# A change to a kernel

A Trainium2 kernel in raw Bass. Each change is traced through the code before it is run; then its result is given, and at the end why.

## The inputs

From the reference program:

~~~python
kernel_name = 'mk_prb_d1_jaxref_r8_ec47f4'
_drawn_inputs = setup_inputs
def setup_inputs(seed: int=0):
    np.random.seed(seed)
    _w = jnp.asarray
    def _L0_attn_setup():
        import jax, jax.numpy as jnp
        import numpy as np
        import math
        N_HEADS = 16
        def _rope_cache(seq_len, head_dim, dtype):
            half = head_dim // 2
            inv_freq = 1.0 / 10000.0 ** (jnp.arange(half, dtype=jnp.float32) / half)
            t = jnp.arange(seq_len, dtype=jnp.float32)
            freqs = jnp.einsum('t,f->tf', t, inv_freq)
            cos = jnp.repeat(jnp.cos(freqs), 2, axis=-1).astype(dtype)
            sin = jnp.repeat(jnp.sin(freqs), 2, axis=-1).astype(dtype)
            return (cos, sin)
        def _rotate_half(x):
            x1 = x[..., ::2]
            x2 = x[..., 1::2]
            return jnp.stack((-x2, x1), axis=-1).reshape(x.shape)
        key = jax.random.key(seed)
        ks = jax.random.split(key, 5)
        B, T, D = (2, 256, 256)
        s = 1.0 / math.sqrt(D)
        return {'x': jax.random.normal(ks[0], (B, T, D), dtype=jnp.float32), 'Wq': jax.random.normal(ks[1], (D, D), dtype=jnp.float32) * s, 'Wk': jax.random.normal(ks[2], (D, D), dtype=jnp.float32) * s, 'Wv': jax.random.normal(ks[3], (D, D), dtype=jnp.float32) * s, 'Wo': jax.random.normal(ks[4], (D, D), dtype=jnp.float32) * s}
    _L0_attn_in = _L0_attn_setup()
    def _L0_ffn_setup():
        import jax, jax.numpy as jnp
        import numpy as np
        BF16 = jnp.bfloat16
        E4M3 = jnp.float8_e4m3fn
        FEATURES = 256
        HIDDEN = 1024
        B, S = (4, 256)
        def _qdot(x, w, out_dtype=BF16):
            return jnp.dot(x.astype(E4M3), w.astype(E4M3), preferred_element_type=out_dtype)
        key = jax.random.key(seed)
        k1, k2, k3 = jax.random.split(key, 3)
        x = jax.random.normal(k1, (B, S, FEATURES), dtype=BF16)
        w_gating = jax.random.normal(k2, (2, FEATURES, HIDDEN), dtype=jnp.float32) / np.sqrt(FEATURES)
        w_linear = jax.random.normal(k3, (HIDDEN, FEATURES), dtype=jnp.float32) / np.sqrt(HIDDEN)
        return {'x': x, 'w_gating': w_gating, 'w_linear': w_linear}
    _L0_ffn_in = _L0_ffn_setup()
    _d = {'L0_attn_x': _L0_attn_in['x'], 'L0_attn_Wq': _L0_attn_in['Wq'], 'L0_attn_Wk': _L0_attn_in['Wk'], 'L0_attn_Wv': _L0_attn_in['Wv'], 'L0_attn_Wo': _L0_attn_in['Wo'], 'L0_ffn_w_gating': _L0_ffn_in['w_gating'], 'L0_ffn_w_linear': _L0_ffn_in['w_linear']}
    _x0 = _d['L0_attn_x']
    _d['L0_attn_x'] = jax.random.normal(jax.random.fold_in(jax.random.key(seed), 1), (4, 512, 256), dtype=_x0.dtype)
    del _x0
    return _d
def setup_inputs(seed=0):
    import zlib
    import numpy as np
    out = dict(_drawn_inputs(seed))
    spreads = {}
    factors = {}
    for name, (base, spread) in spreads.items():
        noise = np.random.default_rng([zlib.crc32(name.encode()), seed]).standard_normal(out[name].shape)
        drawn = base * np.exp(spread * noise) if base else spread * noise
        out[name] = jnp.asarray(drawn.astype(out[name].dtype))
    for name, factor in factors.items():
        out[name] = (out[name] * factor).astype(out[name].dtype)
    return out
~~~

## The kernel

This version passes the check below. Parts that the changes do not touch are left out, as marked.

~~~python
from contextlib import ExitStack
import numpy as np
import concourse.bass as bass
from concourse import mybir
ALU = mybir.AluOpType
ACT = mybir.ActivationFunctionType
AX = mybir.AxisListType
F32, F32R, BF16 = mybir.dt.float32, mybir.dt.float32r, mybir.dt.bfloat16
FP8, U16, U32 = mybir.dt.float8e4, mybir.dt.uint16, mybir.dt.uint32
P = 128
B, T, D = 4, 512, 256
H, HD = 16, 16
F = 1024
TT = T // P
C = D // P
FM = F // P
HG = 4
G = H // HG
MROW = 4 * HD
SCALE = HD ** -0.5
EPS = 1e-5
NEG = -1e30
ROUND = 1.5 * 2.0 ** 20
TINY = 2.0 ** -6
ROUND_B = 1.5 * 2.0 ** 4
UNITS = [(3, h, 1) for h in range(4)] + [(2, h, 1) for h in range(4)] + [(1, 0, 2), (1, 2, 2), (0, 0, 4)]
NU = len(UNITS)
TILE_UNITS = ((3, 4), (2, 8), (1, 10), (0, 11))
EARLY = 2 * (TT - 1)
TAIL_UNITS = (range(3, 5), range(5, 7), range(7, 8), range(8, NU))
PARTS = ((0, 0), (0, 1), (1, 0))
def width(tile):
    return P * (tile + 1)
def build(nc, x, wq, wk, wv, wo, w_gating, w_linear, rope, out):
    with ExitStack() as ctx:
        def sb(name, shape, dt=F32, at=ctx):
            return at.enter_context(nc.sbuf_tensor(name, shape, dt))
        def sem(name):
            return ctx.enter_context(nc.semaphore(name))
        q_scr = nc.dram_tensor("q_scr", [B, C, 8, 2, HD, T], F32, kind="Internal").ap()
        k_scr = nc.dram_tensor("k_scr", [B, C, 8, 3, HD, T], F32, kind="Internal").ap()
        res = sb("res", [P, B * TT, D])
# ... lines 43 to 51 left out
        q_st, k_st = [sb("q_st0", [P, HG, T], F32R)], [sb("k_st0", [P, HG, T], F32R)]
        with ExitStack() as prep:
            w_gu = [sb(f"w_raw_gu{n}", [P, C, F], at=prep) for n in range(2)]
            w_dn = sb("w_raw_dn", [P, FM, D], at=prep)
# ... lines 56 to 71 left out
        denom = [sb(f"denom{n}", [P, TT, HG]) for n in range(2)]
        with ExitStack() as pa:
            act8 = sb("act8", [P, FM, T], BF16, at=pa)
            xn = sb("xn", [P, TT, D], at=pa)
# ... lines 76 to 86 left out
            summed = [sb(f"summed{n}", [P, 2, T], BF16, at=pa) for n in range(2)]
        with ExitStack() as pb:
            attn = sb("attn", [P, C, TT, P], at=pb)
            attn_t = [sb(f"attn_t_{part}", [P, C, TT, P], F32R, at=pb) for part in "hl"]
# ... lines 91 to 93 left out
        def ps(name, shape):
            return ctx.enter_context(nc.psum_tensor(name, shape, F32))
# ... lines 96 to 100 left out
        DOWN_BANK = (0, 1, 7, 2)
        LAST_DOWN_BANK = (3, 4, 5, 6)
        W_BANK = (0, 1, 2, 7)
        s_x0, s_x, s_w = sem("x0_loaded"), sem("x_loaded"), [sem(f"w_loaded{n}") for n in range(4)]
# ... lines 105 to 111 left out
        s_stat0, s_stat, s_rstd, s_lnp = sem("ln_sums"), sem("ln_stats"), sem("rstd_ready"), sem("ln_pool_step")
# ... lines 113 to 124 left out
        s_s1, s_s1r = sem("s1_done"), sem("s1_reduced")
        s_mh, s_m = sem("max_hi_ready"), sem("max_parts_ready")
        s_mt, s_mte = sem("max_turned"), sem("max_turned_copied")
        s_s2, s_exp, s_sel = sem("s2_done"), sem("exp_done"), sem("probs_masked")
        s_vz, s_vs = sem("v_stack_set"), sem("v_stack_ready")
        s_pv, s_pve = sem("pv_done"), sem("pv_copied")
        s_ot, s_den, s_norm = sem("pv_turned"), sem("denominator_ready"), sem("attn_ready")
        s_atl = sem("attn_t_lo_ready")
        s_at, s_ate, s_y, s_ye, s_out = (sem("attn_turned"), sem("attn_t_hi_ready"), sem("wo_done"),
                                         sem("y_ready"), sem("out_stored"))
        s_held = sem("held")
        def hold(engine):
            engine.sem_inc(s_held, 1)
        def w_chunk(n):
            return w_gu[n // 2][:, n % 2, :] if n < 4 else w_dn[:, 4 * (n - 4):4 * (n - 3), :].rearrange(
                "p m d -> p (m d)")
        def w8_chunk(n):
            return w_gu8[:, n // 2, n % 2, :] if n < 4 else w_dn8[:, 4 * (n - 4):4 * (n - 3), :].rearrange(
                "p m d -> p (m d)")
        out_t = out.rearrange("b (t p) d -> b p t d", p=P)
        block = ctx.enter_context(nc.Block())
        def offloaded(j, k):
            return isinstance(j, int) and j == B - 1 and k > 1
        def s1_bank(n, u):
            return 7 if isinstance(n, int) and n == 0 and u < EARLY else u % 3
        @block.sync
        def _(sp):
            for s, credit in ((s_qkt, 2), (s_down, TT), (s_prod, 2), (s_a8, 1), (s_a8v, 1), (s_pst, 1),
                              (s_qk, 2), (s_lo, 1), (s_res, 3), (s_scr, 160), (s_s1r, 3), (s_exp, 3),
                              (s_pv, 1), (s_norm, 1), (s_ye, 2)):
                sp.sem_inc(s, credit)
            xr = x.rearrange("b (t p) d -> p (b t) d", p=P)
            sp.dma_start(res[:, 0:TT, :], xr[:, 0:TT, :]).then_inc(s_x0, 16)
            def load_w(n, w):
                sp.dma_start(w_raw[:, C * n:C * n + C, :],
                             w.rearrange("(c p) i -> p c i", p=P)).then_inc(s_w[n], 16)
            sp.dma_start(w_gu[0][:, 0, :], w_gating[0, 0:P]).then_inc(s_gu[0], 16)
            for n, w in enumerate((wq, wk, wv)):
                load_w(n, w)
            sp.dma_start(w_gu[0][:, 1, :], w_gating[0, P:2 * P]).then_inc(s_gu[1], 16)
            sp.dma_start(w_gu[1][:], w_gating[1].rearrange("(c p) f -> p c f", p=P)).then_inc(s_gu[2], 16)
            sp.dma_start(rope_sb[:], rope).then_inc(s_rope, 16)
            load_w(3, wo)
            sp.dma_start(w_dn[:], w_linear.rearrange("(m p) d -> p m d", p=P)).then_inc(s_dn, 16)
            for b in range(1, B):
                sp.dma_start(res[:, b * TT:(b + 1) * TT, :], xr[:, b * TT:(b + 1) * TT, :]).then_inc(s_x, 16)
                sp.wait_ge(s_x, 16 * b)
# ... lines 172 to 181 left out
            def store_parts(i):
                sp.wait_ge(s_hi, TT * i + TT)
                hold(sp)
                sp.wait_ge(s_lo, TT * i + TT + 1)
                hold(sp)
                b = bass.ds(i, 1)
                for c in range(C):
                    for n in range(2):
                        sp.dma_start(q_scr[b, c, :, n], hl[:, n, c, :].bitcast(F32)).then_inc(s_scr, 16)
                    for n in range(3):
                        sp.dma_start(k_scr[b, c, :, n], hl[:, n % 2, C + c, :].bitcast(F32)).then_inc(s_scr, 16)
                sp.wait_ge(s_scr, 160 * i + 320)
                hold(sp)
            def load_stacks(i, g):
                hold(sp)
                c, h0 = g // 2, HG * (g % 2)
                b = bass.ds(i, 1)
                src_q = q_scr[b, c, h0:h0 + HG].rearrange("b h a d t -> (b a d) h t")
                src_k = k_scr[b, c, h0:h0 + HG].rearrange("b h a d t -> (b a d) h t")
                for n in range(2):
                    sp.dma_start(q_st[g][32 * n:32 * n + 32].bitcast(F32), src_q).then_inc(s_stk[g], 16)
                    sp.dma_start(k_st[g][32 * n:32 * n + 32].bitcast(F32),
                                 src_k[HD * n:HD * n + 32]).then_inc(s_stk[g], 16)
                sp.dma_start(q_st[g][MROW:MROW + 2].bitcast(F32),
                             q_st[g][MROW + 2:MROW + 4].bitcast(F32)).then_inc(s_stk[g], 16)
            def store_max(n, g):
                sp.wait_ge(s_mte, n + 1)
                hold(sp)
                for a in range(2):
                    row = q_st[g][MROW + a:MROW + a + 1].bitcast(F32).rearrange("r h (t q) -> r (h t) q", t=TT)
                    sp.dma_start(row, m_t[16 * a:16 * a + 16, :].bitcast(F32)).then_inc(s_ml[g], 16)
            def store_y(i):
                sp.wait_ge(s_ye, 2 * i + 4)
                hold(sp)
                sp.dma_start(out_t[bass.ds(i, 1)].rearrange("b p t d -> (b p) t d"),
                             res[:, bass.ds(TT * i, TT), :]).then_inc(s_out, 16)
            with sp.Fori(0, B - 2) as i:
                store_parts(i)
            for g in range(G):
                load_stacks(0, g)
            store_parts(B - 2)
            store_parts(B - 1)
            store_max(0, 0)
            store_max(1, 1)
            def step(i, g, last=False):
                n = G * i + g
                if not last:
                    sp.wait_ge(s_s2, NU * n + NU + 1)
                    load_stacks(i + 1, g)
                if not (last and g >= 2):
                    store_max(n + 2, (g + 2) % G)
            with sp.Fori(0, B - 1) as i:
                for g in range(G):
                    step(i, g)
                store_y(i)
            for g in range(G):
                step(B - 1, g, last=True)
            store_y(B - 1)
            sp.wait_ge(s_out, 16 * B)
        @block.gpsimd
        def _(pool):
            pool.memset(half[:], -0.5).then_inc(s_lnp, 1)
            pool.memset(shift[:], -TINY * ROUND).then_inc(s_relu, 1)
            pool.memset(ident[:], 0.0).then_inc(s_cpool, 1)
            pool.memset(mask_b[:], 0.0).then_inc(s_cpool, 1)
            pool.wait_ge(s_cpool, 2)
            pool.affine_select(ident[:], ident[:], [[-1, P]], ALU.not_equal, 1.0,
                               base=0, channel_multiplier=1).then_inc(s_cpool, 1)
            pool.affine_select(mask_b[:], mask_b[:], [[-1, P]], ALU.is_ge, NEG,
                               base=0, channel_multiplier=1).then_inc(s_const, 1)
            pool.wait_ge(s_cpool, 3)
            pool.tensor_copy(ident_b[:], ident[:]).then_inc(s_const, 1)
            def rstds(j):
                pool.wait_ge(s_stat, TT * j + TT)
                hold(pool)
                pool.tensor_scalar(rstd[:], mean_var[:, :, 1], EPS, None, ALU.add).then_inc(s_lnp, 1)
                pool.wait_ge(s_lnp, j + 2)
                hold(pool)
                pool.tensor_tensor(rstd[:], rstd[:], half[:], ALU.pow).then_inc(s_rstd, 1)
                if not isinstance(j, int):
                    pool.wait_ge(s_rstd, j + 1)
                    hold(pool)
                    pool.tensor_tensor(offset[:], mean_var[:, :, 0], rstd[:], ALU.mult).then_inc(s_off, 1)
                    pool.wait_ge(s_off, 2 * j - 1)
                    hold(pool)
                    pool.tensor_scalar(offset[:], offset[:], -1.0, None, ALU.mult).then_inc(s_off, 1)
            pool.wait_ge(s_const, 2)
            pool.memset(q_st[0][MROW:P].bitcast(F32), 0.0).then_inc(s_low, 1)
            pool.memset(k_st[0][MROW:P].bitcast(F32), 0.0).then_inc(s_low, 1)
            pool.wait_ge(s_low, 2)
            rstds(0)
            pool.wait_ge(s_rstd, 1)
            pool.memset(k_st[0][MROW:MROW + 2].bitcast(F32), 1.0).then_inc(s_low, 1)
            pool.wait_ge(s_low, 3)
            for n in range(2):
                pool.memset(v_st[n][:], 0.0).then_inc(s_vz, 1)
            pool.wait_ge(s_vz, 2)
            for n in range(2):
                pool.memset(v_st[n][:, :, :, HD:HD + 1], 1.0).then_inc(s_vz, 1)
            pool.wait_ge(s_vz, 4)
            def w_round(n):
                pool.wait_ge(s_wsum, n + 1)
                pool.tensor_tensor(w8_chunk(n), w_chunk(n), w_big[:, n % 2, :], ALU.subtract).then_inc(s_w8[n], 1)
            def add_qk(j, k):
                pool.wait_ge(s_rot, TT * j + k + 1)
                pool.wait_ge(s_qkt, TT * j + k + 1)
                pool.tensor_tensor(qk[k % 2][:], rot1[k % 2][:], rot2[k % 2][:], ALU.add).then_inc(s_qk, 1)
            def body(i, last=False):
                for k in range(TT):
                    if k + 1 < TT:
                        add_qk(i, k + 1)
                        if k == 0 and not last:
                            rstds(i + 1)
                    if offloaded(i, k):
                        pool.wait_ge(s_pst, 3 * (TT * i + k) + 3)
                        pool.tensor_tensor(summed[k % 2][:], prod[:], big[k % 2][:], ALU.add).then_inc(s_pst, 1)
                    if k + 1 < TT or offloaded(i, k):
                        pool.wait_ge(s_pst, 3 * (TT * i + k) + 4)
                        pool.wait_ge(s_down, TT * i + TT)
                        pool.tensor_tensor(act8[:, 2 * k:2 * k + 2, :], summed[k % 2][:], big[k % 2][:],
                                           ALU.subtract).then_inc(s_a8 if k + 1 < TT else s_a8v, 1)
                if not last:
                    add_qk(i + 1, 0)
            for n in range(3):
                w_round(n)
            add_qk(0, 0)
            for n in range(4, 6):
                w_round(n)
            with pool.Fori(0, B - 1) as i:
                body(i)
            body(B - 1, last=True)
            def load_v(i, g):
                src = v_all[:, bass.ds(C * i + g // 2, 1), :, 64 * (g % 2):64 * (g % 2) + 64]
                pool.tensor_copy(v_st[g % 2][:, :, :, 0:HD],
                                 src.rearrange("p o t (h d) -> p (o t) h d", h=HG)).then_inc(s_vs, 1)
            def select(n, g, tile, upto):
                pool.wait_ge(s_exp, NU * n + upto + 3)
                hold(pool)
                diag = probs[g % 2][tile][:, :, 0:P]
                pool.affine_select(diag, diag, [[0, HG], [1, P]], ALU.is_ge, 0.0,
                                   base=0, channel_multiplier=-1).then_inc(s_sel, 1)
            pool.wait_ge(s_ve, TT * B)
            load_v(0, 0)
            for tile, upto in TILE_UNITS:
                select(0, 0, tile, upto)
            def step(i, g, last=False):
                n = G * i + g
                if not (last and g == G - 1):
                    pool.wait_ge(s_pv, n + 1)
                    load_v(i + (g + 1) // G, (g + 1) % G)
                    for tile, upto in TILE_UNITS:
                        select(n + 1, g + 1, tile, upto)
            with pool.Fori(0, B - 1) as i:
                for g in range(G):
                    step(i, g)
            for g in range(G):
                step(B - 1, g, last=True)
        @block.scalar
        def _(act):
            def w_constant(n):
                act.wait_ge(s_wmag, n + 1)
                if n >= 2:
                    act.wait_ge(s_w8[n - 2], 1)
                act.activation(w_big[:, n % 2, :], w_mag[:, n % 2, :], ACT.Relu, bias=shift[:],
                               scale=ROUND).then_inc(s_relu, 1)
                act.wait_ge(s_relu, n + 2)
                act.activation(w_big[:, n % 2, :], w_big[:, n % 2, :], ACT.Copy,
                               bias=TINY * ROUND).then_inc(s_wbig, 1)
            def turned_w(n):
                act.wait_ge(s_wt, n + 1)
                dst = w_qkv[0][:, :, n * D:(n + 1) * D] if n < 3 else w_o[0][:]
                act.copy(dst, bank[W_BANK[n]].rearrange("p (c o) -> p c o", c=C)).then_inc(s_wh, 1)
            def turned_xn(j):
                act.wait_ge(s_xt, j + 1)
                for c in range(C):
                    act.copy(xn_t[0][:, c], pair_g[:, c]).then_inc(s_xh, 1)
            def eight_bits(j):
                for c in range(C):
                    act.wait_ge(s_xl, C * j + c + 1)
                    hold(act)
                    act.activation(xn_8[:, c], pair_g[:, c], ACT.Copy, saturate=False).then_inc(s_x8, 1)
                act.wait_ge(s_x8, C * j + C)
                hold(act)
                act.copy(xn_t8[:], xn_8[:]).then_inc(s_xb, 1)
            def copy_v(j, k):
                act.wait_ge(s_qkv, TT * j + k + 1)
                act.copy(v_all[:, bass.ds(C * j, C), k, :],
                         bank[1][:, 0:D].rearrange("p (c f) -> p c f", c=C)).then_inc(s_ve, 1)
            def gelu(j, k):
                act.wait_ge(s_ga, TT * j + k + 1)
                act.wait_ge(s_prod, TT * j + k + 1)
                act.activation(gate[k % 2][:], pair_g[:], ACT.Gelu_apprx_tanh).then_inc(s_gel, 1)
                act.wait_ge(s_up, TT * j + k + 1)
                act.copy(up[k % 2][:], pair_u[:]).then_inc(s_upc, 1)
# ... lines 376 to 390 left out
            def layernorm(j):
                act.wait_ge(s_off, 2 * j)
                hold(act)
                for k in range(TT):
                    act.activation(xn[:, k:k + 1, :], res[:, bass.ds(TT * j + k, 1), :], ACT.Identity,
                                   bias=offset[:, k:k + 1], scale=rstd[:, k:k + 1]).then_inc(s_xn, 1)
            def body(i, last=False):
                def hi(k):
                    act.wait_ge(s_qkt, TT * i + k + 3)
                    act.wait_ge(s_scr, 160 * i + 160)
                    act.copy(hl[:, 0, :, k * P:(k + 1) * P],
                             bank[2].rearrange("p (c t) -> p c t", c=4)).then_inc(s_hi, 1)
                for k in range(TT):
                    if k > 0:
                        gelu(i, k)
                    if k == 2 and not last:
                        layernorm(i + 1)
                    if k + 1 < TT:
                        copy_v(i, k + 1)
                    elif not last:
                        turned_xn(i + 1)
                    hi(k)
                if not last:
                    eight_bits(i + 1)
                    copy_v(i + 1, 0)
                    gelu(i + 1, 0)
            with act.Fori(0, B - 1) as i:
                body(i)
            body(B - 1, last=True)
            def turned_max(n):
                act.wait_ge(s_mt, n + 1)
                act.copy(m_t[:], bank[7][0:2 * HG * TT, 0:P]).then_inc(s_mte, 1)
            turned_max(0)
            def turned_attn(i, c):
                act.wait_ge(s_at, C * i + c + 1)
                act.copy(attn_t[0][:, c], bank[7].rearrange("p (t q) -> p t q", t=TT)).then_inc(s_ate, 1)
            def copy_pv(n):
                act.wait_ge(s_pv, n + 2)
                act.copy(pv_sb[:], bank[6][:]).then_inc(s_pve, 1)
            def step(i, g, first=False, last=False):
                n = G * i + g
                final = last and g == G - 1
                out_step = g == G - 1 and not first
                if final:
                    turned_attn(i, 0)
                else:
                    for u, (tile, h, nh) in enumerate(UNITS):
                        act.wait_ge(s_s2, NU * (n + 1) + u + 1)
                        w = width(tile)
                        act.activation(probs[(g + 1) % 2][tile][:, h:h + nh, :],
                                       bank[3 + u % 3][:, 0:nh * w].rearrange("p (h q) -> p h q", h=nh),
                                       ACT.Exp, scale=SCALE).then_inc(s_exp, 1)
                        if u == 2 and not (last and g >= 2):
                            turned_max(n + 2)
                        if u == 5 and out_step:
                            turned_attn(i, 0)
                        if u == 5 and not first:
                            copy_pv(n)
                        if u == 9 and out_step:
                            turned_attn(i, 1)
                if final:
                    copy_pv(n)
                    turned_attn(i, 1)
            step(-1, G - 1, first=True)
            with act.Fori(0, B - 1) as i:
                for g in range(G):
                    step(i, g)
            for g in range(G):
                step(B - 1, g, last=True)
        @block.vector
        def _(dve):
            def layer_stats(j):
                if isinstance(j, int):
                    dve.wait_ge(s_x0, 16)
                else:
                    dve.wait_ge(s_x, 16 * j)
                for k in range(TT):
                    dve.bn_stats(stats[:, k:k + 1, :], res[:, bass.ds(TT * j + k, 1), :]).then_inc(s_stat0, 1)
                dve.wait_ge(s_stat0, TT * j + TT)
                hold(dve)
                for k in range(TT):
                    dve.bn_aggr(mean_var[:, k, :], stats[:, k, :]).then_inc(s_stat, 1)
            def layernorm_first():
                dve.wait_ge(s_rstd, 1)
                for k in range(TT):
                    dve.tensor_scalar(xn[:, k, :], res[:, k, :], mean_var[:, k, 0:1], rstd[:, k:k + 1],
                                      ALU.subtract, ALU.mult).then_inc(s_xn, 1)
            def turned_xn(j):
                for c in range(C):
                    dve.wait_ge(s_xh, C * j + c + 1)
                    dve.tensor_tensor(xn_t[1][:, c], pair_g[:, c], xn_t[0][:, c].bitcast(F32),
                                      ALU.subtract).then_inc(s_xl, 1)
            def turned_w(n):
                dve.wait_ge(s_wh, n + 1)
                k = slice(n * D, (n + 1) * D) if n < 3 else slice(0, D)
                hi, lo = w_qkv if n < 3 else w_o
                dve.tensor_tensor(lo[:, :, k], bank[W_BANK[n]].rearrange("p (c o) -> p c o", c=C),
                                  hi[:, :, k].bitcast(F32), ALU.subtract).then_inc(s_wl, 1)
            def w_magnitude(n):
                dve.wait_ge(s_gu[min(n, 2)] if n < 4 else s_dn, 16)
                if n >= 2:
                    dve.wait_ge(s_wbig, n - 1)
                dve.tensor_scalar(w_mag[:, n % 2, :].bitcast(U32), w_chunk(n).bitcast(U32), 0x7F800000, None,
                                  ALU.bitwise_and).then_inc(s_wmag, 1)
            def w_sum(n):
                dve.wait_ge(s_wbig, n + 1)
                dve.tensor_tensor(w_chunk(n), w_chunk(n), w_big[:, n % 2, :], ALU.add).then_inc(s_wsum, 1)
# ... lines 498 to 515 left out
            def rope_part(k, lo, n):
                return rope_sb[:, k, lo:lo + n].unsqueeze(1).broadcast_to([P, 2 * H, n])
            def rotary(j, k):
                dve.wait_ge(s_qkv, TT * j + k + 1)
                dve.wait_ge(s_qk, TT * j + k + 1)
                src = bank[0].rearrange("p (h d) -> p h d", h=2 * H)
                pairs = bank[0].rearrange("p (h e o) -> p h e o", h=2 * H, o=2)
                r2 = rot2[k % 2][:].rearrange("p (h e o) -> p h e o", h=2 * H, o=2)
                dve.tensor_tensor(rot1[k % 2][:].rearrange("p (h d) -> p h d", h=2 * H), src,
                                  rope_part(k, 0, HD), ALU.mult)
                dve.tensor_tensor(r2[:, :, :, 0], pairs[:, :, :, 1], rope_part(k, 16, 8), ALU.mult)
                dve.tensor_tensor(r2[:, :, :, 1], pairs[:, :, :, 0], rope_part(k, 24, 8),
                                  ALU.mult).then_inc(s_rot, 1)
            def add_down(i, k, banks=DOWN_BANK):
                dve.wait_ge(s_down, TT * i + k + 5)
                t = bass.ds(TT * i + k, 1)
                dve.tensor_tensor(res[:, t, :], bank[banks[k]][:, 0:D].unsqueeze(1), res[:, t, :],
                                  ALU.add).then_inc(s_res, 1)
            def reduce_max(n, g, units):
                for u in units:
                    tile, h, nh = UNITS[u]
                    w = width(tile)
                    dve.wait_ge(s_s1, NU * n + u + 1)
                    dve.tensor_reduce(m_neg[g % 2][:, h:h + nh, tile],
                                      bank[s1_bank(n, u)][:, 0:nh * w].rearrange("p (h k) -> p h k", h=nh),
                                      AX.X, ALU.max, negate=True).then_inc(s_s1r, 1)
                if units[-1] < NU - 1:
                    return
                dve.wait_ge(s_s1r, NU * n + NU + 3)
                if not isinstance(n, int) or n >= 2:
                    dve.wait_ge(s_mt, n - 1)
                parts = m_parts[g % 2]
                dve.tensor_copy(parts[:, 0], m_neg[g % 2][:]).then_inc(s_mh, 1)
                dve.wait_ge(s_mh, n + 1)
                dve.tensor_tensor(parts[:, 1], m_neg[g % 2][:], parts[:, 0].bitcast(F32),
                                  ALU.subtract).then_inc(s_m, 1)
            def product(j, k, between=lambda: None):
                o, step = k % 2, 3 * (TT * j + k)
                dve.wait_ge(s_upc, TT * j + k + 1)
                dve.wait_ge(s_gel, TT * j + k + 1)
                dve.wait_ge(s_pst, step + 1)
                dve.tensor_tensor(prod[:], up[o][:], gate[o][:], ALU.mult).then_inc(s_prod, 1)
                dve.wait_ge(s_prod, TT * j + k + 3)
                if k != 1:
                    dve.wait_ge(s_a8, 3 * j + max(1, k))
                else:
                    dve.wait_ge(s_a8v, j + 1)
                dve.tensor_scalar(big[o][:].bitcast(U16), prod[:].bitcast(U16), 0x7F80, None,
                                  ALU.bitwise_and).then_inc(s_pst, 1)
                between()
                dve.wait_ge(s_pst, step + 2)
                dve.tensor_scalar(big[o][:], big[o][:], TINY, ROUND_B, ALU.max, ALU.mult).then_inc(s_pst, 1)
                dve.wait_ge(s_pst, step + 3)
                if offloaded(j, k):
                    return
                dve.tensor_tensor(summed[o][:], prod[:], big[o][:], ALU.add).then_inc(s_pst, 1)
                if k + 1 == TT:
                    dve.wait_ge(s_pst, step + 4)
                    dve.wait_ge(s_down, TT * j + TT)
                    dve.tensor_tensor(act8[:, 2 * k:2 * k + 2, :], summed[o][:], big[o][:],
                                      ALU.subtract).then_inc(s_a8v, 1)
            def body(i, last=False):
                def lo(k):
                    dve.wait_ge(s_hi, TT * i + k + 1)
                    dve.tensor_tensor(hl[:, 1, :, k * P:(k + 1) * P],
                                      bank[2].rearrange("p (c t) -> p c t", c=4),
                                      hl[:, 0, :, k * P:(k + 1) * P].bitcast(F32),
                                      ALU.subtract).then_inc(s_lo, 1)
                for k in range(TT):
                    if last and k > 0:
                        reduce_max(0, 0, [2 * k - 1])
                    if k + 1 < TT:
                        rotary(i, k + 1)
                        if last:
                            reduce_max(0, 0, [2 * k])
                    elif not last:
                        turned_xn(i + 1)
                    if k == 0 and not last:
                        layer_stats(i + 1)
                    if 0 < k < TT - 1:
                        product(i, k, lambda k=k: lo(k))
                    elif k:
                        product(i, k)
                        lo(k)
                    else:
                        lo(k)
                if last:
                    reduce_max(0, 0, range(EARLY, NU))
                    reduce_max(1, 1, range(3))
                    for k, units in enumerate(TAIL_UNITS):
                        add_down(i, k, LAST_DOWN_BANK)
                        reduce_max(1, 1, units)
                else:
                    rotary(i + 1, 0)
                    add_down(i, 0)
                    add_down(i, 1)
                    product(i + 1, 0)
                    add_down(i, 2)
                    add_down(i, 3)
            rotary(0, 0)
            w_sum(4)
            turned_w(3)
            w_sum(5)
            product(0, 0)
            with dve.Fori(0, B - 1) as i:
                body(i)
            body(B - 1, last=True)
            def normalise(n, g):
                dve.wait_ge(s_ot, n + 1)
                src = bank[6].rearrange("p (t h e) -> p t h e", t=TT, h=HG)
                dve.reciprocal(denom[g % 2][:], src[:, :, :, HD]).then_inc(s_den, 1)
                dve.wait_ge(s_den, n + 1)
                c, o = g // 2, 64 * (g % 2)
                dve.tensor_tensor(attn[:, c, :, o:o + 64].rearrange("p t (h d) -> p t h d", h=HG),
                                  src[:, :, :, 0:HD],
                                  denom[g % 2][:].unsqueeze(3).broadcast_to([P, TT, HG, HD]),
                                  ALU.mult).then_inc(s_norm, 1)
            def turned_attn(i, c):
                dve.wait_ge(s_ate, C * i + c + 1)
                dve.tensor_tensor(attn_t[1][:, c], bank[7].rearrange("p (t q) -> p t q", t=TT),
                                  attn_t[0][:, c].bitcast(F32), ALU.subtract).then_inc(s_atl, 1)
            def add_attention(i, banks):
                for n in range(2):
                    dve.wait_ge(s_y, 2 * i + n + 1)
                    t = bass.ds(TT * i + 2 * n, 2)
                    dve.tensor_tensor(res[:, t, :], bank[banks[n]].rearrange("p (t d) -> p t d", t=2),
                                      res[:, t, :], ALU.add).then_inc(s_ye, 1)
            def step(i, g, first=False, last=False):
                n = G * i + g
                more = not (last and g > 0)
                out_step = g == G - 1 and not first
                before = 8 if out_step else 9
                if more:
                    reduce_max(n + 3, g + 3, range(6))
                if out_step:
                    turned_attn(i, 0)
                if more:
                    reduce_max(n + 3, g + 3, range(6, before))
                if not first:
                    normalise(n, g)
                if more:
                    reduce_max(n + 3, g + 3, range(before, 10))
                if out_step:
                    turned_attn(i, 1)
                if more:
                    reduce_max(n + 3, g + 3, range(10, NU))
                if out_step:
                    add_attention(i, (0, 1) if last else (6, 7))
            step(-1, G - 1, first=True)
            with dve.Fori(0, B - 1) as i:
                for g in range(G):
                    step(i, g)
            for g in range(G):
                step(B - 1, g, last=True)
        @block.tensor
        def _(pe):
            pe.wait_ge(s_cpool, 3)
            pe.wait_ge(s_const, 2)
            def turn_w(n):
                pe.wait_ge(s_w[n], 16)
                for c in range(C):
                    for o in range(C):
                        last = pe.transpose(bank[W_BANK[n]][:, c * D + o * P:c * D + (o + 1) * P],
                                            w_raw[:, C * n + o, c * P:(c + 1) * P], ident[:])
                last.then_inc(s_wt, 1)
            def turn_xn(j):
                for k in range(TT):
                    pe.wait_ge(s_xn, TT * j + k + 1)
                    for c in range(C):
                        last = pe.transpose(pair_g[:, c, k * P:(k + 1) * P], xn[:, k, c * P:(c + 1) * P],
                                            ident[:])
                last.then_inc(s_xt, 1)
            def qkv(j, k):
                if k == 0:
                    pe.wait_ge(s_xl, C * j + C)
                if k or not isinstance(j, int):
                    pe.wait_ge(s_rot, TT * j + k)
                    pe.wait_ge(s_ve, TT * j + k)
                if k == 1:
                    pe.wait_ge(s_res, TT * j + 1)
                for c in range(C):
                    for n, (a, b) in enumerate(PARTS):
                        flags = {"start": c + n == 0, "stop": c + n == C + 1}
                        tokens = xn_t[a][:, c, k * P:(k + 1) * P]
                        pe.matmul(bank[0][:], tokens, w_qkv[b][:, c, 0:2 * D], **flags)
                        last = pe.matmul(bank[1][:, 0:D], tokens, w_qkv[b][:, c, 2 * D:3 * D], **flags)
                last.then_inc(s_qkv, 1)
            def s1(n, g, units, mask_first=False):
                for u in units:
                    tile, h, nh = UNITS[u]
                    w = width(tile)
                    if s1_bank(n, u) == 7:
                        pe.wait_ge(s_s1r, u + 3)
                    else:
                        pe.wait_ge(s_s1r, NU * n + u + (2 if u < 2 else 1))
                    b = bank[s1_bank(n, u)]
                    diag = b[:, 0:nh * w].rearrange("p (h k) -> p h k", h=nh)[:, :, w - P:w]
                    def mask():
                        return pe.matmul(diag, ident_b[:], mask_b[:].unsqueeze(1).broadcast_to([P, nh, P]),
                                         start=mask_first, stop=not mask_first, skip_group_check=True)
                    if mask_first:
                        mask()
                    for hh in range(nh):
                        last = pe.matmul(b[:, hh * w:(hh + 1) * w],
                                         q_st[g][:, h + hh, tile * P:(tile + 1) * P], k_st[g][:, h + hh, 0:w],
                                         start=(hh == 0 and not mask_first), stop=(hh == nh - 1 and mask_first),
                                         skip_group_check=True)
                    if not mask_first:
                        last = mask()
                    last.then_inc(s_s1, 1)
            def turn_max(n, g):
                pe.wait_ge(s_m, n + 1)
                if not isinstance(n, int) or n > 0:
                    pe.wait_ge(s_mte, n)
                pe.transpose(bank[7][0:2 * HG * TT, 0:P],
                             m_parts[g % 2][:].bitcast(F32).rearrange("p a h t -> p (a h t)"),
                             ident[:]).then_inc(s_mt, 1)
            def down(i, k, banks=DOWN_BANK):
                for m in range(FM):
                    if k == 0 and m == FM - 2:
                        pe.wait_ge(s_a8v, i + 2)
                    last = pe.matmul(bank[banks[k]][:, 0:D], act8[:, m, k * P:(k + 1) * P], w_dn8[:, m, :],
                                     start=(m == 0), stop=(m == FM - 1))
                last.then_inc(s_down, 1)
            def gate_up(j, k):
                if k == 0:
                    pe.wait_ge(s_xb, j + 1)
                if k or not isinstance(j, int):
                    pe.wait_ge(s_gel, TT * j + k)
                    pe.wait_ge(s_upc, TT * j + k)
                for w, (pair, s) in enumerate(((pair_g, s_ga), (pair_u, s_up))):
                    for o in range(2):
                        m = 2 * k + o
                        for c in range(C):
                            done = pe.matmul(pair[:, o, :], w_gu8[:, w, c, m * P:(m + 1) * P],
                                             xn_t8[:, c, :], start=(c == 0), stop=(c == C - 1))
                    done.then_inc(s, 1)
            def body(i, last=False):
                def turn_qk(k):
                    pe.wait_ge(s_qk, TT * i + k + 3)
                    pe.wait_ge(s_lo, TT * i + k + 1)
                    if k == 0:
                        pe.wait_ge(s_res, TT * i + 3)
                    for c in range(4):
                        done = pe.transpose(bank[2][:, c * P:(c + 1) * P], qk[k % 2][:, c * P:(c + 1) * P],
                                            ident[:])
                    done.then_inc(s_qkt, 1)
                if last:
                    pe.wait_ge(s_stk[0], 80)
                for k in range(TT):
                    if k > 0:
                        gate_up(i, k)
                        if last:
                            s1(0, 0, [2 * k - 1])
                    if k + 1 < TT:
                        qkv(i, k + 1)
                    elif not last:
                        pe.wait_ge(s_gel, TT * i + TT)
                        turn_xn(i + 1)
                    if last and k == 0:
                        pe.wait_ge(s_res, TT * i + 2)
                    if last and k + 1 < TT:
                        s1(0, 0, [2 * k])
                    turn_qk(k)
                if last:
                    pe.wait_ge(s_ve, TT * B)
                    s1(0, 0, range(EARLY, 8))
                    pe.wait_ge(s_lo, TT * B + 1)
                    s1(0, 0, range(8, NU))
                    pe.wait_ge(s_stk[1], 80)
                    s1(1, 1, range(3))
                else:
                    qkv(i + 1, 0)
                    gate_up(i + 1, 0)
                    pe.wait_ge(s_rot, TT * i + TT + 1)
                    pe.wait_ge(s_ve, TT * i + TT + 1)
                    pe.wait_ge(s_lo, TT * i + TT + 1)
                for n in (4, 5):
                    pe.wait_ge(s_w8[n], 1)
                pe.wait_ge(s_a8, 3 * i + 4)
                if last:
                    for k, units in enumerate(TAIL_UNITS):
                        down(i, k, LAST_DOWN_BANK)
                        if k == 1:
                            turn_max(0, 0)
                        s1(1, 1, units)
                else:
                    for k in range(TT):
                        down(i, k)
            for n in range(3):
                turn_w(n)
            turn_xn(0)
            pe.wait_ge(s_wh, 3)
            pe.wait_ge(s_wl, 3)
            qkv(0, 0)
            turn_w(3)
            for n in range(4):
                pe.wait_ge(s_w8[n], 1)
            gate_up(0, 0)
            with pe.Fori(0, B - 1) as i:
                body(i)
            body(B - 1, last=True)
            def s2(n, g, u):
                tile, h, nh = UNITS[u]
                w, j = width(tile), TT - 1 - tile
                b = bank[3 + u % 3]
                pe.wait_ge(s_exp, NU * n + u + (2 if u < 2 else 1))
                for hh in range(nh):
                    last = pe.matmul(b[:, hh * w:(hh + 1) * w], k_st[g][:, h + hh, j * P:(j + 1) * P],
                                     q_st[g][:, h + hh, j * P:T], start=True, stop=True)
                last.then_inc(s_s2, 1)
            def pv(n, g, tile):
                j = TT - 1 - tile
                pe.wait_ge(s_sel, TT * n + j + 1)
                if j == 0:
                    pe.wait_ge(s_vs, n + 1)
                    pe.wait_ge(s_norm, n + 1)
                for h in range(HG):
                    last = pe.matmul(bank[6][32 * h:32 * h + 32, j * P:T], v_st[g % 2][:, j, h, :],
                                     probs[g % 2][tile][:, h, :], start=(j == 0), stop=(j == TT - 1))
                if j == TT - 1:
                    last.then_inc(s_pv, 1)
            def turn_pv(n):
                pe.wait_ge(s_pve, n + 1)
                for t in range(TT):
                    last = pe.transpose(bank[6][:, t * P:(t + 1) * P], pv_sb[:, t * P:(t + 1) * P], ident[:])
                last.then_inc(s_ot, 1)
# ... lines 843 to 850 left out
            def project(k, c, banks=(6, 7)):
                for n, (a, b) in enumerate(PARTS):
                    last = pe.matmul(bank[banks[k // 2]][:, D * (k % 2):D * (k % 2) + D], attn_t[a][:, c, k, :],
                                     w_o[b][:, c, :], start=(c + n == 0 and k % 2 == 0), stop=(c + n == C + 1),
                                     skip_group_check=True)
                if c == C - 1 and k % 2:
                    last.then_inc(s_y, 1)
            pe.wait_ge(s_res, TT * B + 3)
            def step(i, g, first=False, last=False):
                n = G * i + g
                ga, gb, gc = g, (g + 1) % G, (g + 3) % G
                more = not (last and g > 0)
                final = last and g == G - 1
                out_step = g == G - 1 and not first
                if more:
                    pe.wait_ge(s_stk[gc], 80 * (i + (g + 3) // G) + 80)
                if not final:
                    pe.wait_ge(s_ml[gb], 32 * (i + (g + 1) // G) + 32)
                if final:
                    turn_attn(i, 0)
                for u in range(NU):
                    if more and u % 2:
                        s1(n + 3, gc, [u], mask_first=True)
                    if not final:
                        s2(n + 1, gb, u)
                    if u == 2 and not (last and g >= 2):
                        if g == 0:
                            pe.wait_ge(s_ye, 2 * i + 2)
                        turn_max(n + 2, g + 2)
                    if not first:
                        if g == 0 and u == 0:
                            pe.wait_ge(s_ye, 2 * i + 1)
                        for tile in {0: (3,), 2: (2,), 4: (1, 0)}.get(u, ()):
                            pv(n, ga, tile)
                    if u == 5 and out_step and not final:
                        pe.wait_ge(s_mte, n + 3)
                        turn_attn(i, 0)
                    if u == 8 and final:
                        pe.wait_ge(s_atl, C * i + 1)
                        for k in range(TT):
                            project(k, 0, (0, 1))
                    if more and u % 2 == 0:
                        s1(n + 3, gc, [u])
                    if u == 8 and not first:
                        turn_pv(n)
                    if u == 9 and out_step:
                        turn_attn(i, 1)
                if final:
                    pe.wait_ge(s_atl, C * i + C)
                    for k in range(TT):
                        project(k, 1, (0, 1))
                elif out_step:
                    project(0, 0)
                    project(1, 0)
                    pe.wait_ge(s_ate, C * i + C)
                    pe.wait_ge(s_atl, C * i + C)
                    project(0, 1)
                    project(1, 1)
                    for c in range(C):
                        project(2, c)
                        project(3, c)
            step(-1, G - 1, first=True)
            with pe.Fori(0, B - 1) as i:
                for g in range(G):
                    step(i, g)
            for g in range(G):
                step(B - 1, g, last=True)
def rotary_table():
    half = HD // 2
    inv_freq = np.float32(1.0) / np.float32(10000.0) ** (np.arange(half, dtype=np.float32) / np.float32(half))
    angle = np.arange(T, dtype=np.float32)[:, None] * inv_freq.astype(np.float32)[None, :]
    cos, sin = np.cos(angle), np.sin(angle)
    table = np.concatenate([np.repeat(cos, 2, axis=1), -sin, sin], axis=1).astype(np.float32)
    return np.ascontiguousarray(table.reshape(TT, P, 32).transpose(1, 0, 2))
_INS = ["L0_attn_x", "L0_attn_Wq", "L0_attn_Wk", "L0_attn_Wv", "L0_attn_Wo", "L0_ffn_w_gating", "L0_ffn_w_linear"]
def kernel(**inputs):
    import concourse.bacc as bacc
    from concourse.bass_utils import run_bass_kernel_spmd
    nc = bacc.Bacc("TRN2", target_bir_lowering=False, num_devices=1)
    arrays, args = {}, []
    for name in _INS:
        arrays[name] = np.ascontiguousarray(inputs[name])
    arrays["rotary_table"] = rotary_table()
    for name, a in arrays.items():
        args.append(nc.dram_tensor(name, a.shape, mybir.dt.from_np(a.dtype), kind="ExternalInput").ap())
    args.append(nc.dram_tensor("out", (B, T, D), F32, kind="ExternalOutput").ap())
    build(nc, *args)
    return run_bass_kernel_spmd(nc, [arrays], core_ids=[0]).results[0]["out"]
~~~

## The check

Each version is built for the chip and then run in the instruction-level simulator with its race detector on. The run must end, and the outputs must be finite and agree with the reference within bounds. A version can fail by a data race, a semaphore race, a deadlock, NaN or inf, wrong values, a read of memory that it has not written, or a refusal by the build. The simulator fills memory that was never written with NaN and refuses most reads of bytes that still belong to an earlier tile. The race detector takes semaphore waits and drains, with what follows from them, as order. Queue order serves between TensorE's matmuls and transposes, except in the row-tile case below; on another engine it does not order a compute instruction's write after an earlier compute instruction's read, whatever the distance. It also counts as data races, when nothing orders them, two engines on one PSUM bank and 32-partition quadrant, reads included; two matmuls from different row tiles of one tiling mode into one bank and quadrant; and two Pool instructions in which different Q7 cores both read or both write the same 16 partitions, the cores being counted from each operand's start partition. A wait on an engine's compute instruction covers its earlier compute instructions. Most reads of SBUF or PSUM bytes last written under another tensor's name are refused, padding included.

## Change 1, to the kernel above

~~~diff
--- before.py
+++ after.py
@@ -144,9 +144,9 @@
         out_t = out.rearrange("b (t p) d -> b p t d", p=P)
         block = ctx.enter_context(nc.Block())
         def offloaded(j, k):
-            return isinstance(j, int) and j == B - 1 and k > 1
+            return j == B - 1 and k > 1
         def s1_bank(n, u):
-            return 7 if isinstance(n, int) and n == 0 and u < EARLY else u % 3
+            return 7 if n == 0 and u < EARLY else u % 3
         @block.sync
         def _(sp):
             for s, credit in ((s_qkt, 2), (s_down, TT), (s_prod, 2), (s_a8, 1), (s_a8v, 1), (s_pst, 1),
@@ -215,7 +215,7 @@
                 hold(sp)
                 sp.dma_start(out_t[bass.ds(i, 1)].rearrange("b p t d -> (b p) t d"),
                              res[:, bass.ds(TT * i, TT), :]).then_inc(s_out, 16)
-            with sp.Fori(0, B - 2) as i:
+            for i in range(B - 2):
                 store_parts(i)
             for g in range(G):
                 load_stacks(0, g)
@@ -230,7 +230,7 @@
                     load_stacks(i + 1, g)
                 if not (last and g >= 2):
                     store_max(n + 2, (g + 2) % G)
-            with sp.Fori(0, B - 1) as i:
+            for i in range(B - 1):
                 for g in range(G):
                     step(i, g)
                 store_y(i)
@@ -258,7 +258,7 @@
                 pool.wait_ge(s_lnp, j + 2)
                 hold(pool)
                 pool.tensor_tensor(rstd[:], rstd[:], half[:], ALU.pow).then_inc(s_rstd, 1)
-                if not isinstance(j, int):
+                if j > 0:
                     pool.wait_ge(s_rstd, j + 1)
                     hold(pool)
                     pool.tensor_tensor(offset[:], mean_var[:, :, 0], rstd[:], ALU.mult).then_inc(s_off, 1)
@@ -307,7 +307,7 @@
             add_qk(0, 0)
             for n in range(4, 6):
                 w_round(n)
-            with pool.Fori(0, B - 1) as i:
+            for i in range(B - 1):
                 body(i)
             body(B - 1, last=True)
             def load_v(i, g):
@@ -331,7 +331,7 @@
                     load_v(i + (g + 1) // G, (g + 1) % G)
                     for tile, upto in TILE_UNITS:
                         select(n + 1, g + 1, tile, upto)
-            with pool.Fori(0, B - 1) as i:
+            for i in range(B - 1):
                 for g in range(G):
                     step(i, g)
             for g in range(G):
@@ -414,7 +414,7 @@
                     eight_bits(i + 1)
                     copy_v(i + 1, 0)
                     gelu(i + 1, 0)
-            with act.Fori(0, B - 1) as i:
+            for i in range(B - 1):
                 body(i)
             body(B - 1, last=True)
             def turned_max(n):
@@ -452,7 +452,7 @@
                     copy_pv(n)
                     turned_attn(i, 1)
             step(-1, G - 1, first=True)
-            with act.Fori(0, B - 1) as i:
+            for i in range(B - 1):
                 for g in range(G):
                     step(i, g)
             for g in range(G):
@@ -460,7 +460,7 @@
         @block.vector
         def _(dve):
             def layer_stats(j):
-                if isinstance(j, int):
+                if j == 0:
                     dve.wait_ge(s_x0, 16)
                 else:
                     dve.wait_ge(s_x, 16 * j)
@@ -542,7 +542,7 @@
                 if units[-1] < NU - 1:
                     return
                 dve.wait_ge(s_s1r, NU * n + NU + 3)
-                if not isinstance(n, int) or n >= 2:
+                if n >= 2:
                     dve.wait_ge(s_mt, n - 1)
                 parts = m_parts[g % 2]
                 dve.tensor_copy(parts[:, 0], m_neg[g % 2][:]).then_inc(s_mh, 1)
@@ -617,7 +617,7 @@
             turned_w(3)
             w_sum(5)
             product(0, 0)
-            with dve.Fori(0, B - 1) as i:
+            for i in range(B - 1):
                 body(i)
             body(B - 1, last=True)
             def normalise(n, g):
@@ -662,7 +662,7 @@
                 if out_step:
                     add_attention(i, (0, 1) if last else (6, 7))
             step(-1, G - 1, first=True)
-            with dve.Fori(0, B - 1) as i:
+            for i in range(B - 1):
                 for g in range(G):
                     step(i, g)
             for g in range(G):
@@ -688,7 +688,7 @@
             def qkv(j, k):
                 if k == 0:
                     pe.wait_ge(s_xl, C * j + C)
-                if k or not isinstance(j, int):
+                if k or j > 0:
                     pe.wait_ge(s_rot, TT * j + k)
                     pe.wait_ge(s_ve, TT * j + k)
                 if k == 1:
@@ -725,7 +725,7 @@
                     last.then_inc(s_s1, 1)
             def turn_max(n, g):
                 pe.wait_ge(s_m, n + 1)
-                if not isinstance(n, int) or n > 0:
+                if n > 0:
                     pe.wait_ge(s_mte, n)
                 pe.transpose(bank[7][0:2 * HG * TT, 0:P],
                              m_parts[g % 2][:].bitcast(F32).rearrange("p a h t -> p (a h t)"),
@@ -740,7 +740,7 @@
             def gate_up(j, k):
                 if k == 0:
                     pe.wait_ge(s_xb, j + 1)
-                if k or not isinstance(j, int):
+                if k or j > 0:
                     pe.wait_ge(s_gel, TT * j + k)
                     pe.wait_ge(s_upc, TT * j + k)
                 for w, (pair, s) in enumerate(((pair_g, s_ga), (pair_u, s_up))):
@@ -812,7 +812,7 @@
             for n in range(4):
                 pe.wait_ge(s_w8[n], 1)
             gate_up(0, 0)
-            with pe.Fori(0, B - 1) as i:
+            for i in range(B - 1):
                 body(i)
             body(B - 1, last=True)
             def s2(n, g, u):
@@ -910,7 +910,7 @@
                         project(2, c)
                         project(3, c)
             step(-1, G - 1, first=True)
-            with pe.Fori(0, B - 1) as i:
+            for i in range(B - 1):
                 for g in range(G):
                     step(i, g)
             for g in range(G):
~~~

### Trace

**Step 1. The hunks in order.**
- `offloaded` and `s1_bank` drop `isinstance(..., int)`. They choose Pool or DVE for `summed`/`act8`, and bank 7 or `u % 3`.
- sync: two `Fori` loops become Python `range` (`store_parts`; `step` and `store_y`). They touch `q_scr`, `k_scr`, `q_st`, `k_st`, `m_t`, `res` and `s_scr`, `s_stk`, `s_ml`, `s_out`.
- gpsimd: `rstds` tests `j > 0`; two loops unrolled (`rstd`, `offset`, `act8`, `v_st`, `probs`).
- scalar: two loops unrolled (`xn`, `hl`, `gate`, `up`, `probs`, `pv_sb`).
- vector: `layer_stats` tests `j == 0`; `reduce_max` tests `n >= 2`; two loops unrolled.
- tensor: `qkv` and `gate_up` test `j > 0`; `turn_max` tests `n > 0`; two loops unrolled.

**Step 2. Does `offloaded` choose differently?** Loop trips call `body(i)` with i = 0, 1, 2, where `j == 3` is false. The one loop call reaching j = 3 is `product(i + 1, 0)` at i = 2, with k = 0, so `k > 1` fails. `body(3, last=True)` gives true at k = 2, 3, as before. Pool and DVE use the same function with the same j, so `s_pst` gets its three increments per product from a consistent engine. No choice moves.

**Step 3. Does `s1_bank` send a new unit to bank 7?** Bank 7 needs n = 0. The attention steps call `s1(n + 3, ...)` and `reduce_max(n + 3, ...)`. The smallest n is G·(-1)+3 = -1, in `step(-1, G - 1, first=True)`, giving 2. Trip i = 0, g = 0 gives 3; the last useful call, in step(3, 0), gives 15. Only the explicit `s1(0, 0, ...)` and `reduce_max(0, 0, ...)` have n = 0. Both sides of each handover agree.

**Step 4. The `j` tests.** `rstds(0)` skips the offset part; `rstds(i + 1)` has j = 1, 2, 3 and takes it. At j = 1 the first product brings `s_off` to 1, the wait is 2·1-1 = 1, and the second brings it to 2, which `layernorm(1)` awaits through `act.wait_ge(s_off, 2 * j)`. At j = 3 the values are 5 and 6. A plain int test left in place would have starved this wait, but the line now reads `if j > 0:`.

`layer_stats(i + 1)` has j = 1 to 3, so it waits on `s_x` at 16, 32, 48. The sync loop increments `s_x` three times before any store, and `rstds`/`layernorm` follow from that data. `res` for batch 1 is thus not read on `s_x0`.

`qkv(i + 1, 0)` has j ≥ 1 and keeps both waits: at j = 1, `s_rot >= 4` and `s_ve >= 4`. `gate_up(1, 0)` keeps `s_gel >= 4` and `s_upc >= 4`. At j = 0, k = 0 all are skipped as before.

**Step 5. The `n` tests.** `reduce_max` in the loop has n = 3 to 14, so `n >= 2` holds and `s_mt >= n - 1` stays; at n = 3 that is 2. The calls with n = 0 and 1 still skip it. `turn_max(n + 2, ...)` in the loop starts at 2, so `s_mte >= n` stays. Every printed `isinstance` has been replaced; none is left to change branch silently.

**Step 6. Are int arguments legal where only loop variables went before?** `bass.ds` already receives ints: `store_parts(B - 2)`, `load_stacks(0, g)`, `add_down` from `body(B - 1)`, `load_v(0, 0)`, `store_y(B - 1)`. `layernorm` was called only with a symbolic j among the printed calls, but its slice `res[:, bass.ds(TT * j + k, 1), :]` is the form used by `layer_stats(0)`, if called in the left-out start-up, and certainly by `add_down`. At j = 3, k = 3 the row is 15 of 16. `load_v(i + (g + 1) // G, ...)` at i = 2, g = 3 reads index C·3 = 6. All are in range.

**Step 7. Does Python scope capture a changing `i`?** `hi`, `lo` and `turn_qk` sit inside `body(i)` and use its parameter. `lambda k=k: lo(k)` is called inside `product`, before the next trip. `step`, `store_parts` and `store_y` take i as a parameter. Nothing binds late.

**Step 8. Did the loop edge carry ordering now lost?** The question concerns same-engine reuse across trips, as the Trainium skill warns that VectorE's drain does not make a same-engine dependency safe.
- `stats`: bn_stats for j = 2 rewrites it after bn_aggr of j = 1 read it. That read increments `s_stat`, then Pool, ACT's `s_xn`, PE's `s_xt`, ACT's `s_xh`, and `turned_xn(1)` waits on `s_xh` before `layer_stats(2)`. Closed.
- `rstd` and `offset`: Pool rewrites them for j = 2 after `s_stat >= 12`, which follows that same chain, including ACT's reads.
- `prod`: `dve.wait_ge(s_pst, step + 1)` with credit 1 requires all three increments of the previous product. At j = 1, k = 0 it asks 13 = 1 + 12.
- `big[0]` at j = 1, k = 0: `s_a8 >= 4` means Pool's three subtracts of j = 0 are done, k = 2 included. `big[1]` at k = 1: `s_a8v >= 2` means k = 3 is done.
- `rot1[k % 2]`: `s_qk >= TT*j + k + 1` with credit 2 means the add two places back has finished.
- `hl`: ACT's `s_scr >= 160*i + 160` has all ten stores of the previous trip landed; DVE follows through `s_hi`.
- `xn_8`: rewritten after `s_xl` of the next j, behind PE's `gate_up`, which waited on `s_xb`.

**Step 9. The attention loops at a trip edge, step(0, 3) to step(1, 0).**
- `m_neg`: units of n + 3 are reduced after `s_s1`, and PE issues them after `s_ml` for n + 1, which follows `s_m` of n + 1. The older reader is ordered.
- `m_t`: `turned_max(n + 2)` follows that PE wait on the store of n + 1.
- `denom`: reuse follows `s_norm` through `pv` and `s_ot`.
- `pv_sb`: ACT's `s_pv >= n + 2` comes from PE matmuls queued after `turn_pv(n - 1)`.

Ordering rests on semaphores, with TensorE queue order.

**Step 10. Counts, waits and build.** Every trip emits the same waits and increments with the value now immediate. `store_parts` reaches 160·3+320 = 800, already an immediate. No wait was removed, so no new cycle and no new increment to meet a wait. No tensor grows. Unrolled code is some thousands of instructions, and the simulator gets the same dynamic stream without branches. `turn_attn` is partly left out; its printed calls pass the same i.

**Step 11. Weighing.** No fault was found. The riskiest new access is the read of `res` for batch 1 in `layer_stats(1)`, closed by `if j == 0:` sending it to `dve.wait_ge(s_x, 16 * j)`; next is `offset`, closed by `if j > 0:`. The forecast is that the unrolled version behaves as the loop did and passes.

Verdict before the run: it passes the check (chance of passing: 95 in 100).

### Result

The version passed the check. It also gave the right result on a Trainium2 chip.

## Why change 1 passed

A near version failed with a data race:

~~~text
RaceCondition: Single-core race (core 0)
READ(res) without proper synchronization with prior op WRITE(res) that updates x_loaded to 16, but this READ only waited on x_loaded >= 0. The prior op is SDMA packets on HWDGE queue of SP (qSPDynamicHW) engines 0,1,2,3,4,5,6,7,8,9,10,11,12,13,14,15 (#10 on engine 0).
Prior Instruction I-77 :  SP DMACopy out=[dt.float32@res_set+1024:[[4096, 128], [256, 4], [1, 256]]] in=[dt.float32@L0_attn_x_set+131072:[[256, 128], [32768, 4], [1, 256]]] queue=qSPDynamicHW mode=Copy oob_is_err=True cce_op=AluOpType.bypass single_packet=False ant_dge_precooked=True  update:S[x_loaded]+=16
[cut]
~~~

From that version to this one:

~~~diff
--- before.py
+++ after.py
@@ -145,7 +145,7 @@
         block = ctx.enter_context(nc.Block())
         def offloaded(j, k):
-            return isinstance(j, int) and j == B - 1 and k > 1
+            return j == B - 1 and k > 1
         def s1_bank(n, u):
-            return 7 if isinstance(n, int) and n == 0 and u < EARLY else u % 3
+            return 7 if n == 0 and u < EARLY else u % 3
         @block.sync
         def _(sp):
@@ -259,5 +259,5 @@
                 hold(pool)
                 pool.tensor_tensor(rstd[:], rstd[:], half[:], ALU.pow).then_inc(s_rstd, 1)
-                if not isinstance(j, int):
+                if j > 0:
                     pool.wait_ge(s_rstd, j + 1)
                     hold(pool)
@@ -461,5 +461,5 @@
         def _(dve):
             def layer_stats(j):
-                if isinstance(j, int):
+                if j == 0:
                     dve.wait_ge(s_x0, 16)
                 else:
@@ -543,5 +543,5 @@
                     return
                 dve.wait_ge(s_s1r, NU * n + NU + 3)
-                if not isinstance(n, int) or n >= 2:
+                if n >= 2:
                     dve.wait_ge(s_mt, n - 1)
                 parts = m_parts[g % 2]
@@ -689,5 +689,5 @@
                 if k == 0:
                     pe.wait_ge(s_xl, C * j + C)
-                if k or not isinstance(j, int):
+                if k or j > 0:
                     pe.wait_ge(s_rot, TT * j + k)
                     pe.wait_ge(s_ve, TT * j + k)
@@ -726,5 +726,5 @@
             def turn_max(n, g):
                 pe.wait_ge(s_m, n + 1)
-                if not isinstance(n, int) or n > 0:
+                if n > 0:
                     pe.wait_ge(s_mte, n)
                 pe.transpose(bank[7][0:2 * HG * TT, 0:P],
@@ -741,5 +741,5 @@
                 if k == 0:
                     pe.wait_ge(s_xb, j + 1)
-                if k or not isinstance(j, int):
+                if k or j > 0:
                     pe.wait_ge(s_gel, TT * j + k)
                     pe.wait_ge(s_upc, TT * j + k)
~~~

In `rstds`, `layer_stats`, `qkv` and `gate_up` the old test `isinstance(j, int)` marked the start-up call. Once `for i in range(B - 1)` replaces `Fori`, every `j` is an int, so these four tests must ask for the value. The other four in the diff already compare a value, so dropping `isinstance` there changes nothing.

The easiest break was `layer_stats`, called as `layer_stats(i + 1)` with j = 1, 2, 3. The lines `if j == 0:` and `else: dve.wait_ge(s_x, 16 * j)` make it wait for 16, 32 and 48.

The near version unrolled the loops but kept `isinstance(j, int)` there. Those calls waited only on `s_x0`, which covers `res[:, 0:TT, :]`. The message names the SP load I-77 into `res_set+1024`. With D = 256 that is row 4, the start of batch 1. It also says the READ waited on `x_loaded >= 0`. The reader is cut off; it is likely a `bn_stats` of `layer_stats(1)`. In the original kernel the loop variable was not an int, so the `s_x` branch was taken.

The deciding rule comes from the code and the message: a read of `res` must be ordered, by a semaphore wait or what follows from one, after the load that filled those rows. The Trainium skill agrees that DMA data has landed only at the full completion increment. The other kept tests, such as `rstds` without its `s_off` increments, were not reported; the message does not show their effect.

The trace in hindsight. The forecast was right. Step 4 decided it: it sent j = 1, 2, 3 to `s_x` at 16, 32, 48 and noted that `res` for batch 1 is not read on `s_x0`, the very access in the near version's message. Recounts agree: `s_off` 1 and 2 at j = 1, 5 and 6 at j = 3; `s_pst` 13; `s_a8` 4; `s_scr` 800; `reduce_max` n = 3 to 14. Step 6 left the `layer_stats(0)` start-up call open as left out, and step 10 noted that `turn_attn` is partly left out. The pass settles the doubt about int arguments in the unrolled calls, and the chip run gave the right result too.

To carry over. When a runtime loop becomes a Python loop, check each test on the type of the loop variable. Trace which semaphore the first unrolled trips wait on, and whether it covers the rows they read.
